# A change to a kernel

A Trainium2 kernel in raw Bass. Each change is traced through the code before it is run; then its result is given, and at the end why.

## The inputs

From the reference program:

~~~python
kernel_name = 'mk_gnn_preln_d2_gnn_r8_59b4fa'
~~~

The reference program's inputs, by name, type and shape:

~~~text
x: float32 [6250, 128]
src: int32 [106250]
dst: int32 [106250]
edge_type_16: int32 [106250]
L0_gnn_W1: float32 [128, 128]
L0_gnn_b1: float32 [128]
L0_gnn_W2: float32 [128, 128]
L0_gnn_b2: float32 [128]
L1_gnn_edge_emb_W: float32 [16, 32]
L1_gnn_msg_W: float32 [128, 160]
L1_gnn_msg_b: float32 [128]
L1_gnn_upd_W: float32 [128, 128]
L1_gnn_upd_b: float32 [128]
L1_gnn_ln_g: float32 [128]
L1_gnn_ln_b: float32 [128]
~~~

## The kernel

This version passes the check below. Parts that the changes do not touch are left out, as marked.

~~~python
import concourse.bass as bass
from concourse import mybir
from contextlib import ExitStack
P = 128
C = 8
GE = C * P
GROUPS_STEP = 4
STEPS_MAIN = 13
BLOCK_C = GROUPS_STEP * C
GROUPS = 2 * STEPS_MAIN * GROUPS_STEP
def gnn_program(nc, N, x, src, dst, first_dst, etype_cols, etype, W1T, b1, W2T, b2, embT, msgWT, msg_b,
                updWT, upd_b, ln_g, ln_b, out):
    fp32 = mybir.dt.float32
    fp16 = mybir.dt.float16
# ... lines 15 to 19 left out
    F = x.shape[1]
    TILES = x.shape[0] // P
    SPILL = 3
    BUCKETS = TILES + SPILL
    ETD, TYPES = embT.shape
    LAYERS = 3
    B = STEPS_MAIN
    FIRST_GROUP = B * GROUPS_STEP
    BLOCK_COLS = (B + 1) * BLOCK_C
    WIN_G, WIN_B = P, 2 * P
    WINDOWS = TILES + 1
    COLS = WINDOWS * P + P
    UNITS = []
    while sum(map(len, UNITS)) < BUCKETS:
        at = sum(map(len, UNITS))
        UNITS.append(range(at, at + (7 if len(UNITS) < 4 else 6)))
    U, J = len(UNITS), 7
    R = 13
    assert sum(map(len, UNITS)) == BUCKETS == 4 * R and U % 2 == 0
    assert N + WIN_G <= COLS and N - 1 + WIN_B <= COLS
    HALVES = ((0, 4), (4, 3))
    STEP = 7
    STEPS = TILES // STEP
    EPS = 1e-5
    K3 = 3
    ctx = ExitStack()
    with ctx:
        def sb(name, shape, dt=fp32):
            return ctx.enter_context(nc.sbuf_tensor(name, shape, dt))
        def sem(name):
            return ctx.enter_context(nc.semaphore(name))
        def sems(name, n):
            return [sem(f"{name}{k}") for k in range(n)]
        tab = [nc.dram_tensor(f"table{k}", (TILES * P, F if k == 2 else K3 * F), fp32 if k == 2 else bf16,
                              kind="Internal").ap() for k in range(LAYERS)]
        tab_v = [t.rearrange("(t p) f -> p t f", p=P) for t in tab]
        src_tab = nc.dram_tensor("src_tab", (B + 1, BUCKETS, P), bf16, kind="Internal").ap()
        type_tab = nc.dram_tensor("type_tab", (B + 1, BUCKETS, P), bf16, kind="Internal").ap()
# ... lines 58 to 62 left out
        src_all = sb("src_all", [P, (GROUPS + 2) * C], i32)
        dst_all = sb("dst_all", [P, GROUPS * C], i32)
        base_all = sb("base_all", [P, GROUPS], i32)
        rel = sb("rel", [P, GROUPS * C])
        far = sb("far", [P, GROUPS * C])
        tile_no = sb("tile_no", [P, BLOCK_COLS], fp16)
# ... lines 69 to 75 stand in the diff
        far_w = sb("far_w", [P, C])
        fb_idx_cols = sb("fb_idx_cols", [P, C], i32)
# ... lines 78 to 85 stand in the diff
        third = sb("third", [P, 1])
        masks = sb("masks", [P, K3])
        ones = sb("ones", [P, P])
        ones_b = sb("ones_b", [P, P], bf16)
        ident = sb("ident", [P, P])
        below = sb("below", [P, P], fp16)
# ... lines 92 to 98 left out
        bias_in = sb("bias_in", [K3, 4, F])
        bias_parts = sb("bias_parts", [K3, 4, F], bf16)
        bias_masks = sb("bias_masks", [K3, K3])
# ... lines 102 to 104 left out
        type_p = sb("type_p", [P, K3, F], bf16)
        type_rows = sb("type_rows", [P, F], bf16)
        idx = [sb(f"idx{s}", [P, C], i32) for s in range(2)]
        rows = [sb(f"rows{s}", [P, C, K3 * F], bf16) for s in range(2)]
# ... lines 109 to 111 left out
        hot_b = [h[:, :, :].rearrange("p c f -> p (c f)").bitcast(bf16)[:, 0:GE].rearrange("p (c f) -> p c f", f=P)
                 for h in hot]
        src_in = [sb(f"src_in{s}", [P, J * P], bf16) for s in range(2)]
        src_hot = [sb(f"src_hot{s}", [P, J * P], bf16) for s in range(2)]
# ... lines 116 to 119 left out
        htab = sb("htab", [P, TILES, K3 * F], bf16)
# ... lines 121 to 128 left out
        def carve(region, at, shape, dt, size):
# ... lines 130 to 132 left out
            a = region[0:shape[0], at // 4:(at + n * size + 3) // 4]
# ... lines 134 to 136 left out
            return a, at + (n * size + 3) // 4 * 4
        def carver(region):
            at = [0]
            def take(shape, dt=fp32, size=4):
                a, at[0] = carve(region, at[0], shape, dt, size)
                return a
            return take
        region_a = sb("region_a", [P, 6300])
        take = carver(region_a)
# ... lines 146 to 153 stand in the diff
        rslot = [take([P, n, F]) for _, n in HALVES]
        oslot = [take([P, n, F]) for _, n in HALVES]
        has_in = [take([K3, n * P], bf16, 2) for _, n in HALVES]
        rinv = [take([P, n * P]) for _, n in HALVES]
        region_b = sb("region_b", [P, 7500])
        take = carver(region_b)
        BC, T = BLOCK_C, TILES
        in_tile = take([P, T, BC], fp16, 2)
        seen = take([P, T, BC], fp16, 2)
        prod = take([P, T, BC], fp16, 2)
        scan_mask = take([P, T, BC], fp16, 2)
        coded = take([P, 2 * BUCKETS, BC], fp16, 2)
        slot_hot = take([P, BC, P], fp16, 2)
# ... lines 167 to 173 stand in the diff
        bias_f = [take([K3, 4, F]) for _ in range(2)]
        bias_p = [take([K3, 4, F], bf16, 2) for _ in range(K3)]
        take = carver(region_b)
        types_in = [take([P, GE], i32) for _ in range(2)]
        types_hot = [take([P, GE], bf16, 2) for _ in range(2)]
        btypes_in = [take([P, J * P], bf16, 2) for _ in range(2)]
        btypes_hot = [take([P, J * P], bf16, 2) for _ in range(2)]
        tile_cols = sb("tile_cols", [P, T], fp16)
        banks = ctx.enter_context(nc.psum_tensor("banks", [P, 8, 512], fp32))
        sum_ps = [banks[:, 0, 2 * s * P:(2 * s + 1) * P] for s in range(2)]
        cnt_ps = [banks[:, 0, (2 * s + 1) * P:(2 * s + 2) * P] for s in range(2)]
        bsum_ps = banks[:, 1, 0:WIN_B]
        bcnt_ps = banks[:, 2, 0:WIN_B]
        before_ps = banks[:, 3, 0:T]
        table_ps = banks[:, 3, 64:64 + 2 * BUCKETS]
        code_T_ps = banks[0:BUCKETS, 3, 256:512]
        pick_ps = [banks[:, 4 + k, 0:K3 * F] for k in range(4)]
        type_ps = banks[:, 2:4, :].rearrange("p b (c f) -> p (b c) f", f=F)
        message_ps = [banks[:, 4 + 2 * s:6 + 2 * s, :].rearrange("p b (t f) -> p (b t) f", f=F) for s in range(2)]
# ... lines 193 to 207 left out
        hot_ready = sems("hot_ready", 4)
# ... lines 209 to 216 left out
        src_loaded = sems("src_loaded", U)
        src_hot_ready = sem("src_hot_ready")
        dst_hot_ready = sem("dst_hot_ready")
        unit_picked = sem("unit_picked")
# ... lines 221 to 226 stand in the diff
        coded_ready = sem("coded_ready")
        table_done = sem("table_done")
        code_f_ready = sem("code_f_ready")
        code_T_done = sem("code_T_done")
# ... lines 231 to 259 left out
        z_ready = sems("z_ready", 2)
        scaled = sems("scaled", 2)
        out_ready = sems("out_ready", 2)
        stored = sems("stored", 2)
# ... lines 264 to 270 stand in the diff
            if peel:
                step(0, True)
            with eng.Fori(1 if peel else 0, n) as i:
                step(i, False)
        class Steps:
            def __init__(self, eng):
                self.eng, self.base, self.n = eng, 0, 0
            def done(self, ins):
                ins.then_inc(dve_step, 1)
                self.n += 1
            def wait(self):
                self.eng.wait_ge(dve_step, self.base + self.n)
# ... lines 283 to 290 left out
        class Count:
            def __init__(self, eng, layer, b, first, own=()):
                self.eng, self.layer, self.b, self.first = eng, layer, b, first
                self.K = b + layer * B
# ... lines 295 to 305 left out
            def unit(self, u, last_step=False, since=0):
                return self(U, u + 1 - (U if last_step else 0) - since * B * U)
# ... lines 308 to 319 left out
        part = lambda k: slice(k * F, (k + 1) * F)
# ... lines 321 to 325 left out
        def _(sp):
            sp.dma_start(src_all[:, 0:GROUPS * C], src).then_inc(edges_in, 16)
            sp.dma_start(src_all[:, GROUPS * C:], src[:, FIRST_GROUP * C:(FIRST_GROUP + 2) * C]).then_inc(edges_in, 16)
# ... lines 329 to 332 left out
            for to, w in ((w1, W1T), (w2, W2T), (wm, msgWT[0:F, :]), (wt, msgWT[F:F + ETD, :]), (wu, updWT)):
                sp.dma_start(to[:, :], w).then_inc(weights_in, 16)
            for k in range(P // TYPES):
                sp.dma_start(emb[:, k, :], embT).then_inc(weights_in, 16)
            for k, b in enumerate((b1, b2, msg_b, upd_b)):
                sp.dma_start(bias_in[:, k, :], b.partition_broadcast(K3)).then_inc(weights_in, 16)
# ... lines 339 to 345 left out
            def load_types(to, g, done):
                sp.dma_start(to, etype[bass.ds(g, 1), 0:1, :].rearrange("a r e -> (a r) e").broadcast_to([P, GE]))\
                    .then_inc(done, 16)
            def store_table(i, layer):
                for h in range(2):
# ... lines 351 to 354 left out
                    sp.dma_start(tab_v[layer][:, tiles(i, h), :], oslot[h] if layer == 2 else htab[:, tiles(i, h), :])\
                        .then_inc(stored[h], 16)
            def load_rinv(i, layer, first=False):
                for h, (_, n) in enumerate(HALVES):
                    if not first:
                        sp.wait_ge(mean_ready[h], i * 2 + layer * 2 * STEPS if layer < 2 else i + 4 * STEPS)
                    sp.dma_start(rinv[h], one_row(rinv_tab)[:, nodes(i, h)].broadcast_to([P, n * P])).then_inc(rinv_loaded[h], 16)
            def load_all_rinv(layer):
                sp.wait_ge(added[4], (layer + 1) * B)
                loop(sp, STEPS, lambda i, first: load_rinv(i, layer, first), peel=True)
            def load_unit(layer, b, u):
                slots = len(UNITS[u]) * P
                for k, (tab_, to) in enumerate(((src_tab, src_in), (type_tab, btypes_in))):
                    if k == 0 or layer == 2:
                        sp.dma_start(to[u % 2][:, 0:slots],
                                     tab_[bass.ds(b, 1), UNITS[u][0]:UNITS[u][-1] + 1, :].rearrange("a t s -> a (t s)")
                                     .broadcast_to([P, slots])).then_inc(src_loaded[u], 16)
            store_codes(0, 1)
            loop(sp, STEPS, lambda i, first: store_table(i, 0))
            for layer in range(LAYERS):
                def step(b, first):
                    c = Count(sp, layer, b, first, [(32, 32)] if layer == 0 else [])
                    for u in range(U):
                        if layer == 0:
                            sp.wait_ge(code_T_stored, c(32, 32))
                        if u >= 2 or not first or layer == 0:
                            if not (c.none and u < 2):
                                sp.wait_ge(src_hot_ready, c.unit(u - 2))
# ... lines 383 to 393 left out
                if layer < 2:
                    for u in range(2):
                        sp.wait_ge(src_hot_ready, (layer + 1) * B * U + u - 1)
# ... lines 397 to 416 left out
            with sp.If(sp.value_load(flag[0:1, 0:1], min_val=0, max_val=P) > 0):
                sp.wait_ge(added[4], LAYERS * B)
# ... lines 419 to 422 left out
                loop(sp, GROUPS, fb_step, peel=True)
# ... lines 424 to 431 left out
            sp.wait_ge(code_T_stored, 32 * (B + 1))
        @block.gpsimd
        def _(pool):
            def iota(to, pattern, base, mult):
                nc.gpsimd.iota(to, pattern, base=base, channel_multiplier=mult,
                               allow_small_or_imprecise_dtypes=True).then_inc(consts, 1)
# ... lines 438 to 444 stand in the diff
            iota(part_i[:, 0:1], [[0, 1]], 0, 1)
            nc.gpsimd.memset(ones_b[:, :], 1.0).then_inc(consts, 1)
            nc.gpsimd.memset(eps[:, :], EPS).then_inc(consts, 1)
            nc.gpsimd.memset(ones[:, :], 1.0).then_inc(consts, 1)
# ... lines 449 to 455 left out
            def clear_sums(layer):
                for i in range(STEPS):
                    for h, (t0, n) in enumerate(HALVES):
# ... lines 459 to 462 left out
            def table_complete(layer):
                for h in range(2):
                    pool.wait_ge(stored[h], 16 * STEPS * (layer + 1))
            def gather(layer, to, cols, done):
                for c in range(C):
                    nc.gpsimd.indirect_dma_start(
                        out=to[:, c, :], out_offset=None, in_=tab[layer],
                        in_offset=bass.IndirectOffsetOnAxis(ap=cols[:, c:c + 1], axis=0)).then_inc(done, 16)
            nc.gpsimd.memset(agg[:, :], 0.0).then_inc(sums_cleared, 1)
            for layer in range(LAYERS):
                to = rows_f if layer == 2 else rows
                def step(b, first):
                    c = Count(pool, layer, b, first)
                    for gi in range(GROUPS_STEP):
# ... lines 477 to 505 left out
        def _(act):
            def normalise(i, h, to, func, inp, k):
                t0, n = HALVES[h]
                for j in range(n):
                    t = bass.ds(i * STEP + (t0 + j), 1)
                    last = nc.scalar.activation(to[h][:, j:j + 1, :], inp(j, t), func,
# ... lines 512 to 517 left out
            def first_parts(i, h, layer, what, value):
                what.then_inc(h_ready[h], 1)
                act.wait_ge(h_ready[h], i * 2 + (layer * 2 * STEPS + 1))
                nc.scalar.activation(htab[:, tiles(i, h), part(0)], value[h], ACT.Copy).then_inc(h_ready[h], 1)
            def second_parts(i, layer):
                for h in range(2):
                    act.wait_ge(rest_h[h], i + (layer * STEPS + 1))
                    nc.scalar.activation(htab[:, tiles(i, h), part(1)], rslot[h], ACT.Copy).then_inc(second_h[h], 1)
# ... lines 526 to 534 left out
            act.wait_ge(consts, CONSTS)
            make_std(1)
            def first_rows(i, first, last):
                for h in range(2):
                    first_parts(i, h, 0, normalise(i, h, hslot, ACT.Relu, x_tiles, 0), hslot)
            table_steps(0, first_rows)
            for layer in range(LAYERS):
                def step(b, first):
                    c = Count(act, layer, b, first, [(U, k - 2 * B * U) for k in range(-1, U + 1)] if layer == 2
                              else [(BUCKETS // R, k) for k in range(BUCKETS // R + 1)])
                    for u in range(U):
                        if layer < 2:
                            for j, t in enumerate(UNITS[u]):
                                act.wait_ge(pick_done[t % R], c.bucket(t))
                                nc.scalar.activation(picked[u % 2][:, j, :], pick_ps[t % 4], ACT.Copy)\
# ... lines 550 to 560 stand in the diff
                            nc.scalar.activation(rows_f[gi % 2], rows_f[gi % 2], ACT.Relu).then_inc(msgs_ready[gi], 1)
                loop(act, B, step, peel=layer != 1)
                if layer == 2:
                    act.wait_ge(far_known, 1)
                    with act.If(act.value_load(flag[0:1, 0:1], min_val=0, max_val=P) > 0):
                        def fb_step(g, first):
                            act.wait_ge(fb_pre, g + 1)
                            nc.scalar.activation(rows_f[0], rows_f[0], ACT.Relu).then_inc(fb_msgs, 1)
                        loop(act, GROUPS, fb_step)
                def layer0_rows(i, first, last):
                    for h in range(2):
                        act.wait_ge(post_done[h], i + 1)
                        first_parts(i, h, 1, nc.scalar.activation(hslot[h], post_ps[h][:, 0:HALVES[h][1], :], ACT.Relu),
                                    hslot)
                def layer1_h(i, first):
                    for h in range(2):
                        if not first:
                            act.wait_ge(tr_done[h], i)
                        normalise(i, h, hslot, ACT.Relu, x_tiles, 1).then_inc(z_ready[h], 1)
                def layer1_rows(i, first, last):
                    if not last:
                        layer1_h(i + 1, False)
                    for h in range(2):
                        act.wait_ge(y_done[h], i + 1)
                        if not first:
                            act.wait_ge(stored[h], i * 16 + 16 * 2 * STEPS)
                        first_parts(i, h, 2, nc.scalar.activation(oslot[h], post_ps[h][:, 0:HALVES[h][1], :], ACT.Copy),
# ... lines 588 to 594 left out
            act.wait_ge(added[4], LAYERS * B)
            def input_again(i, first):
                for h in range(2):
                    if not first:
                        act.wait_ge(post_read[h], i + STEPS)
                    normalise(i, h, hslot, ACT.Relu, x_tiles, 1).then_inc(h_ready[h], 1)
# ... lines 601 to 609 left out
        def _(pe):
            def mm(to, left, right, start=True, stop=True):
                return nc.tensor.matmul(to, left, right, start=start, stop=stop)
            pe.wait_ge(weights_in, WEIGHT_LOADS)
            pe.wait_ge(consts, CONSTS)
            mm(setup_ps[:, 0:F], emb[:, :, :].rearrange("e k t -> e (k t)"), wt[:, :]).then_inc(setup_done, 1)
            def window_sum(layer, s):
                for c in range(C):
                    if layer == 2:
                        last = mm(sum_ps[s], rows_f[s][:, c, :], hot[s][:, c, :], c == 0, c == C - 1)
                        continue
                    for k in range(K3):
                        last = mm(sum_ps[s], rows[s][:, c, part(k)], hot_b[s][:, c, :],
                                  (c, k) == (0, 0), (c, k) == (C - 1, K3 - 1))
                return last
            def window_count(s):
                for c in range(C):
                    mm(cnt_ps[s], ones_b[:, :], hot_b[s][:, c, :], c == 0, c == C - 1)
            def type_rows_of_group(s):
                for c in range(C):
                    last = mm(type_ps[:, c, :], types_hot[s][:, c * P:(c + 1) * P], type_rows[:, :])
                return last
            def sort_before(n, before):
# ... lines 633 to 635 left out
                for c in range(BLOCK_C):
                    last = mm(before_ps, below[:, :], in_tile[:, :, c], c == 0, c == BLOCK_C - 1)
                last.then_inc(before_done, 1)
            def sort_table(n):
                pe.wait_ge(coded_ready, n)
                for c in range(BLOCK_C):
                    last = mm(table_ps, slot_hot[:, c, :], coded[:, :, c], c == 0, c == BLOCK_C - 1)
                last.then_inc(table_done, 1)
            def sort_turn(n):
                pe.wait_ge(consts, CONSTS)
                pe.wait_ge(code_f_ready, n)
                for k in range(2):
                    last = nc.tensor.transpose(code_T_ps[:, k * P:(k + 1) * P], code_f[:, k, :], ident[:, :])
                last.then_inc(code_T_done, 1)
            def pick(layer, c, u, j):
                t, slots = UNITS[u][j], slice(j * P, (j + 1) * P)
                left = src_hot[u % 2][:, slots]
                tile = t if t < TILES else bass.ds(c.first_tile + (t - TILES), 1)
                if layer < 2:
                    return mm(pick_ps[t % 4], left, htab[:, tile, :])
                to = message_ps[u % 2][:, j, :]
                for k in range(K3):
                    mm(to, left, htab[:, tile, part(k)], k == 0, False)
                return mm(to, btypes_hot[u % 2][:, slots], type_rows[:, :], False, True)
            def slot_sum(layer, u, j):
# ... lines 661 to 672 stand in the diff
            sort_turn(1)
            far_n = None
            for layer in range(LAYERS):
                def unit(c, u):
                    if u < U:
                        pe.wait_ge(src_hot_ready, c.unit(u))
                    if u > 0:
                        pe.wait_ge(dst_hot_ready, c.unit(u - 1))
                    if u == 1 and not c.none:
                        pe.wait_ge(added[4], c.before())
                        if layer == 0:
                            pe.wait_ge(counted[4], c.before())
# ... lines 685 to 691 stand in the diff
                        if u > 0:
                            pe.wait_ge(messages_ready, c.unit(u - 1, since=2))
                            for j in range(len(UNITS[u - 1])):
                                last = slot_sum(layer, u - 1, j)
                            last.then_inc(unit_summed, 1)
                        return
                    for j in range(J):
                        if u < U and j < len(UNITS[u]):
                            t = UNITS[u][j]
                            if t >= 4 or not c.none:
                                pe.wait_ge(pick_read[(t - 4) % R], c.bucket(t - 4))
                            pick(layer, c, u, j).then_inc(pick_done[t % R], 1)
                        if u > 0 and j < len(UNITS[u - 1]):
                            t = UNITS[u - 1][j]
                            pe.wait_ge(pick_read[t % R], c.bucket(t))
                            last = slot_sum(layer, u - 1, j)
                    if u > 0:
                        last.then_inc(unit_summed, 1)
                def step(b, first):
                    c = Count(pe, layer, b, first, [
                        [(1, 2), (16 * C, 16 * C)] + [(BUCKETS // R, k) for k in range(BUCKETS // R + 1)],
                        [(16 * C, 16 * C)] + [(BUCKETS // R, k) for k in range(BUCKETS // R + 1)],
                        [(U, k - 2 * B * U) for k in range(-1, U + 1)]][layer])
                    c.first_tile = pe.value_load(first_tile[0:1, bass.ds(b * GROUPS_STEP, 1)], min_val=0,
                                                 max_val=TILES - SPILL)
                    for u in range(U):
                        gi = GROUP_AFTER.index(u) if u in GROUP_AFTER else None
                        unit(c, u)
# ... lines 720 to 733 left out
                        pe.wait_ge(hot_ready[gi], c.here())
# ... lines 735 to 752 left out
                if layer == 0:
                    pe.wait_ge(far_ready, 1)
                    mm(setup_ps[0:1, F:F + 1], far_one[:, 0:1], ones[:, 0:1]).then_inc(setup_done, 1)
                    pe.wait_ge(far_known, 1)
                    far_n = pe.value_load(flag[0:1, 0:1], min_val=0, max_val=P)
                with pe.If(far_n > 0):
                    def fb_group(g, first):
# ... lines 760 to 762 left out
                        def fb_window(w, first):
                            if layer == 2:
                                pe.wait_ge(fb_msgs, g + 1)
                            else:
                                pe.wait_ge(fb_gathered, g * (16 * C) + 16 * C * (layer * GROUPS + 1))
# ... lines 768 to 773 left out
                def node_products(h, left, weight, bias, bias_left):
                    for j in range(HALVES[h][1]):
                        at = slice(j * P, (j + 1) * P)
                        mm(post_ps[h][:, j, :], left[h][:, at], weight[:, :], True, False)
                        last = mm(post_ps[h][:, j, :], bias_left(h, at), bias_parts[:, bias, :], False, True)
# ... lines 779 to 792 left out
                if layer == 1:
                    def source_part(i, first):
                        for h, (_, n) in enumerate(HALVES):
# ... lines 796 to 798 left out
                            for j in range(n):
                                last = nc.tensor.transpose(tr_ps[h][:, j * P:(j + 1) * P], hslot[h][:, j, :], ident[:, :])
                            last.then_inc(tr_done[h], 1)
                        for h in range(2):
# ... lines 803 to 805 left out
                            node_products(h, mean_T, wm, 2, lambda h, at: ones_b[0:K3, :]).then_inc(y_done[h], 1)
                    loop(pe, STEPS, source_part, peel=True)
        @block.vector
        def _(dve):
            steps = Steps(dve)
            V = nc.vector
            def chained(*instructions):
                for make in instructions:
                    steps.done(make())
                    steps.wait()
            def tile_stats(source, i, h):
                t0, n = HALVES[h]
                for j in range(n):
                    t = bass.ds(i * STEP + (t0 + j), 1)
                    last = V.bn_stats(stats[:, t, :], source[:, t, :])
                return last
            def mean_and_var():
                steps.wait()
# ... lines 824 to 826 left out
                steps.wait()
# ... lines 828 to 830 left out
                steps.wait()
# ... lines 832 to 838 left out
            def rests(i, layer, value, first=False):
                for h in range(2):
# ... lines 841 to 843 left out
                    V.tensor_tensor(rslot[h], value[h], htab[:, tiles(i, h), part(0)], ALU.subtract).then_inc(rest_h[h], 1)
# ... lines 845 to 860 left out
            def split_over_partitions(value, p0, p1, p2, f0, f1, mask, to):
                chained(lambda: V.tensor_copy(p0, value),
                        lambda: V.tensor_tensor(f0, value, p0, ALU.subtract),
                        lambda: V.tensor_copy(p1, f0),
                        lambda: V.tensor_tensor(p2, f0, p1, ALU.subtract),
# ... lines 866 to 868 left out
                return V.scalar_tensor_tensor(out=to, in0=p2, scalar=mask[:, 2:3], in1=f1, op0=ALU.mult, op1=ALU.add)
# ... lines 870 to 874 left out
            steps.done(V.tensor_tensor(per_group(rel), per_group(dst_all),
                                       base_all[:, :].unsqueeze(2).broadcast_to([P, GROUPS, C]), ALU.subtract))
# ... lines 877 to 879 left out
            block_src, block_rel = src_all[:, 0:BLOCK_COLS], rel[:, 0:BLOCK_COLS]
            chained(lambda: V.tensor_single_scalar(first_tile[:, :], base_all[:, :], 7, op=ALU.arith_shift_right),
# ... lines 882 to 889 left out
                    lambda: V.scalar_tensor_tensor(out=float_c, in0=block_rel, scalar=float(WIN_B - 1), in1=float_c,
                                                   op0=ALU.is_le, op1=ALU.mult),
                    lambda: V.scalar_tensor_tensor(out=codes[:, 1, :], in0=block_rel, scalar=1.0, in1=float_c,
                                                   op0=ALU.add, op1=ALU.mult),
# ... lines 894 to 899 stand in the diff
                    .then_inc(in_tile_ready, 1)
            def sort_scan(n):
                dve.wait_ge(in_tile_ready, n)
                steps.done(V.tensor_tensor_scan(flat(seen), flat(scan_mask), flat(in_tile), 0.0, ALU.mult, ALU.add))
            def sort_before_tiles(n):
                dve.wait_ge(before_done, n)
                steps.wait()
                chained(lambda: V.tensor_tensor(prod, seen, before_ps.unsqueeze(2).broadcast_to([P, T, BC]), ALU.add))
                steps.done(V.tensor_tensor(prod, prod, in_tile, ALU.mult))
            def sort_ranks(b):
                steps.wait()
                chained(lambda: V.tensor_reduce(out=rank1[:, bass.ds(b * BC, BC)], in_=prod.rearrange("p t c -> p c t"),
# ... lines 912 to 919 stand in the diff
                    steps.wait()
                    steps.done(V.scalar_tensor_tensor(out=spill, in0=rank, scalar=float(2 * P), in1=beyond,
                                                      op0=ALU.is_le, op1=ALU.mult))
# ... lines 923 to 929 stand in the diff
                for at, m, code, tiles_of in ((k * BUCKETS, T, split_codes[0], in_tile),
                                              (k * BUCKETS + T, SPILL, split_codes[1], in_tile[:, bass.ds(own, SPILL), :])):
# ... lines 932 to 944 stand in the diff
                V.tensor_copy(code_f, code_i[:, M:3 * M].rearrange("p (k t) -> p k t", k=2)).then_inc(code_f_ready, 1)
            def sort_turned(b, n, stored_before):
                dve.wait_ge(code_T_done, n)
                if stored_before is not None:
# ... lines 949 to 954 stand in the diff
            for i in range(STEPS):
                for h in range(2):
                    steps.done(tile_stats(xres, i, h))
            mean_and_var()
# ... lines 959 to 981 left out
            for k in range(K3):
                steps.done(V.tensor_single_scalar(masks[:, k:k + 1], third[:, :], float(k), op=ALU.is_equal))
# ... lines 984 to 987 left out
            def make_hot(layer, s, cols):
                to = hot[s][:, :, :] if layer == 2 else hot_b[s]
                return V.tensor_tensor(to, (columns if layer == 2 else columns_b)[:, :].unsqueeze(1).broadcast_to([P, C, P]),
                                       cols.unsqueeze(2).broadcast_to([P, C, P]), ALU.is_equal)
# ... lines 992 to 994 left out
            for layer in range(LAYERS):
# ... lines 996 to 1005 left out
                def group_add(gi, b, count, before):
                    dve.wait_ge(summed[gi], count)
                    window_add(gi, b * GROUPS_STEP + (FIRST_GROUP + gi), WIN_G, sum_ps[gi % 2], cnt_ps[gi % 2], before)
                def last_adds(b, count, unit):
                    group_add(3, b, count, count)
                    dve.wait_ge(unit_summed, unit)
                    window_add(4, b * GROUPS_STEP, WIN_B, bsum_ps, bcnt_ps, count)
                cleared_at = 2 if layer == 0 else 2 + layer * (2 * STEPS + 1)
                def main(b, first):
                    c = Count(dve, layer, b, first, [(16, 16), (16 * C, 16 * C)] + [
                        [(1, 2), (32, 32)] + [(BUCKETS // R, k) for k in range(BUCKETS // R + 1)],
                        [(BUCKETS // R, k) for k in range(BUCKETS // R + 1)],
                        [(32, 32 - 2 * B * 16)] + [(U, k - 2 * B * U) for k in range(-1, U + 1)]][layer])
                    def source_hot(u):
                        dve.wait_ge(src_loaded[u], c.here(16) if layer < 2 else c(32, 32 - 2 * B * 16))
                        s, m = u % 2, len(UNITS[u])
                        if layer == 2 and not (first and u < 2):
                            dve.wait_ge(unit_picked, c.unit(u - 2, since=2))
                        elif layer < 2 and not (c.none and u < 2):
                            t = UNITS[u - 2][-1] - (0 if u >= 2 else BUCKETS)
                            dve.wait_ge(pick_done[t % R], c.bucket(t))
                        if layer == 2:
                            V.tensor_scalar(btypes_hot[s][:, 0:m * P], btypes_in[s][:, 0:m * P], type_no[:, 0:1], None,
                                            ALU.is_equal)
                        V.tensor_scalar(src_hot[s][:, 0:m * P], src_in[s][:, 0:m * P], part_no[:, 0:1], None, ALU.is_equal)\
                            .then_inc(src_hot_ready, 1)
# ... lines 1032 to 1047 stand in the diff
                                dve.wait_ge(types_done[(gi + 2) % 4], b if gi < 2 else b + 1)
                            make_types_hot(gi % 2).then_inc(types_hot_ready[gi], 1)
                    def group_rows(gi):
                        g = b * GROUPS_STEP + (FIRST_GROUP + gi)
                        dve.wait_ge(gathered[gi], c.here(16 * C))
                        V.tensor_copy(idx[gi % 2][:, :], src_all[:, bass.ds((g + 2) * C, C)])\
                            .then_inc(idx_ready[(gi + 2) % 4], 1)
# ... lines 1055 to 1060 stand in the diff
                            source_hot(u + 1)
                        if u in GROUP_HOT and (layer == 2 or u > 0):
                            group_hot(GROUP_HOT.index(u))
                        destination_hot(u)
                        if u == 0 and not first:
                            last_adds(b - 1, c.before(), c.unit(U - 1, last_step=True))
                        if u == 0 and layer < 2:
                            group_hot(0)
                        if layer == 0:
# ... lines 1070 to 1077 left out
                                sort_ranks(b + 1)
                                own = sort_codes(b + 1, 0)
                            elif u == 4:
                                sort_codes(b + 1, 1, own)
                            elif u == 6:
# ... lines 1083 to 1090 stand in the diff
                                dve.wait_ge(sums_cleared, cleared_at)
                            group_add(gi, b, c.here(), None if c.none and gi == 0 else c.before() if gi == 0 else c.here())
                rows_at = GROUP_HOT if layer == 2 else GROUP_AFTER
                if layer == 0:
                    steps.loop(B, SORT_STEPS, main, peel=True)
                else:
                    loop(dve, B, main, peel=True)
                if layer == 0:
                    mask = region_b[:, 0:GROUPS * C]
                    spare = region_b[:, GROUPS * C:GROUPS * C + B * BC]
                    halves = ((slice(0, B * BC), WIN_B), (slice(B * BC, GROUPS * C), WIN_G))
                    steps.wait()
                    chained(lambda: V.tensor_single_scalar(mask, rel[:, :], 0.0, op=ALU.is_lt))
                    for at, size in halves:
                        steps.done(V.scalar_tensor_tensor(out=far[:, at], in0=rel[:, at], scalar=float(size - 1),
                                                          in1=mask[:, at], op0=ALU.is_gt, op1=ALU.max))
                    steps.wait()
# ... lines 1108 to 1110 left out
                    chained(lambda: V.scalar_tensor_tensor(out=far[:, at], in0=rank1[:, at], scalar=float(2 * P),
                                                           in1=far[:, at], op0=ALU.is_gt, op1=ALU.max),
                            lambda: V.tensor_tensor(own, in_block(tile_no).rearrange("p (g c) -> p g c", c=C),
                                                    first_tile[:, 0:B * GROUPS_STEP].unsqueeze(2)
                                                    .broadcast_to([P, B * GROUPS_STEP, C]), ALU.subtract),
                            lambda: V.tensor_single_scalar(spare, mask[:, at], 0.0, op=ALU.is_lt),
                            lambda: V.scalar_tensor_tensor(out=spare, in0=mask[:, at], scalar=float(SPILL - 1), in1=spare,
                                                           op0=ALU.is_gt, op1=ALU.max),
                            lambda: V.scalar_tensor_tensor(out=spare, in0=rank1[:, at], scalar=float(P), in1=spare,
# ... lines 1120 to 1127 left out
                dve.wait_ge(added[4], (layer + 1) * B)
                dve.wait_ge(counted[4], B)
# ... lines 1130 to 1134 left out
                with dve.If(far_n > 0):
                    ADDS = 3 * WINDOWS + 1
                    def fb_group(g, first):
                        V.tensor_copy(fb_idx_cols[:, :], src_all[:, bass.ds(g * C, C)]).then_inc(fb_idx, 1)
# ... lines 1139 to 1141 left out
                        dve.wait_ge(fb_gathered, g * (16 * C) + 16 * C * (layer * GROUPS + 1))
# ... lines 1143 to 1145 left out
                        V.tensor_copy(far_w[:, :], far[:, bass.ds(g * C, C)]).then_inc(fb_added, 1)
                        def fb_window(w, first):
                            at = g * WINDOWS + w + (layer * FB_ALL + 1)
                            dve.wait_ge(fb_added, g * ADDS + w * 3 + (layer * ADDS * GROUPS + 1))
                            make_hot(layer, 0, far_w[:, :]).then_inc(fb_hot, 1)
                            dve.wait_ge(fb_hot, at)
                            V.tensor_single_scalar(far_w[:, :], far_w[:, :], float(-P), op=ALU.add).then_inc(fb_added, 1)
# ... lines 1153 to 1161 left out
                    dve.wait_ge(fb_added, (layer + 1) * ADDS * GROUPS)
                if layer == 0:
# ... lines 1164 to 1167 left out
                    steps.wait()
                    steps.done(split_over_partitions(bias_in[:, :, :], *bias_p, *bias_f, bias_masks,
                                                     bias_parts[:, :, :]))
                    steps.wait()
# ... lines 1172 to 1176 left out
                def means(i, first):
                    for h in range(2):
# ... lines 1179 to 1185 left out
                        if layer < 2:
                            V.tensor_single_scalar(has_in[h], rinv[h][0:K3, :], 0.0, op=ALU.is_gt).then_inc(mean_ready[h], 1)
                def residual(i):
                    to = xres if layer == 1 else hres
# ... lines 1190 to 1228 left out
def kernel(**inputs):
# ... lines 1230 to 1234 left out
    N, F = a["x"].shape
# ... lines 1236 to 1267 left out
~~~

## The check

Each version is built for the chip and then run in the instruction-level simulator with its race detector on. The run must end, and the outputs must be finite and agree with the reference within bounds. A version can fail by a data race, a semaphore race, a deadlock, NaN or inf, wrong values, a read of memory that it has not written, or a refusal by the build. The simulator fills memory that was never written with NaN and refuses most reads of bytes that still belong to an earlier tile.

## Change 1, to the kernel above

~~~diff
--- before.py
+++ after.py
@@ -69,7 +69,7 @@
         codes = sb("codes", [P, 2, BLOCK_COLS], fp16)
         first_tile = sb("first_tile", [P, GROUPS], i32)
         rank1 = sb("rank1", [P, BLOCK_COLS])
-        slot_dst = sb("slot_dst", [P, (B + 1) * BUCKETS])
+        slot_dst = sb("slot_dst", [P, (B + 1) * BUCKETS, 2], bf16)
         far_max = sb("far_max", [P, 1])
         far_one = sb("far_one", [P, 1])
         flag = sb("flag", [1, 1], i32)
@@ -78,8 +78,8 @@
         columns = sb("columns", [P, P])
         columns_b = sb("columns_b", [P, P], bf16)
         columns1_b = sb("columns1_b", [P, WIN_B], bf16)
-        columns1 = sb("columns1", [P, WIN_B])
         columns1_h = sb("columns1_h", [P, P], fp16)
+        rel_pairs = sb("rel_pairs", [P, (GROUPS - B * GROUPS_STEP) * C, 2], bf16)
         part_no = sb("part_no", [P, 1])
         part_i = sb("part_i", [P, 2], i32)
         type_no = sb("type_no", [P, 1])
@@ -146,8 +146,10 @@
         dst_hot = [take([P, J, WIN_B], bf16, 2) for _ in range(2)]
         picked = [take([P, J, K3 * F], bf16, 2) for _ in range(2)]
         take = carver(region_a)
-        dst_hot_f = [take([P, J, WIN_B]) for _ in range(2)]
-        messages = [take([P, J, F]) for _ in range(2)]
+        for _ in range(2):
+            take([P, J, WIN_B], bf16, 2)
+        message_parts = [take([P, J, K3 * F], bf16, 2) for _ in range(2)]
+        message_rest = [take([P, J, F]) for _ in range(2)]
         take = carver(region_a)
         mean_T = [take([P, n * P]) for _, n in HALVES]
         hslot = [take([P, n, F]) for _, n in HALVES]
@@ -167,7 +169,8 @@
         code_i = take([P, 3 * BUCKETS], i32)
         code_f = take([P, 2, BUCKETS])
         code_T = take([BUCKETS, 2 * P], bf16, 2)
-        sort_small = take([P, 4, BC])
+        sort_small = take([P, 3, BC])
+        slot_pairs = take([P, BC, 2], fp16, 2)
         split_codes = [take([P, 2, BC], fp16, 2) for _ in range(2)]
         take = carver(region_b)
         take([P, 4000])
@@ -221,6 +224,9 @@
         unit_summed = sem("unit_summed")
         pick_done = sems("pick_done", R)
         pick_read = sems("pick_read", R)
+        first_parts_ready = sem("first_parts_ready")
+        message_rests = sem("message_rests")
+        second_parts_ready = sem("second_parts_ready")
         messages_ready = sem("messages_ready")
         in_tile_ready = sem("in_tile_ready")
         before_done = sem("before_done")
@@ -264,7 +270,7 @@
         out_stored = sems("out_stored", 2)
         EDGE_LOADS = 5 * 16
         WEIGHT_LOADS = (11 + P // TYPES) * 16
-        CONSTS = 13
+        CONSTS = 12
         FB_ALL = GROUPS * WINDOWS
         block = ctx.enter_context(nc.Block())
         def loop(eng, n, step, peel=False):
@@ -438,7 +444,6 @@
             iota(columns[:, :], [[1, P]], 0, 0)
             iota(columns_b[:, :], [[1, P]], 0, 0)
             iota(columns1_b[:, :], [[1, WIN_B]], 1, 0)
-            iota(columns1[:, :], [[1, WIN_B]], 1, 0)
             iota(columns1_h[:, :], [[1, P]], 1, 0)
             iota(tile_cols[:, :], [[1, T]], 0, 0)
             iota(part_no[:, :], [[0, 1]], 0, 1)
@@ -550,11 +555,17 @@
                                     .then_inc(pick_read[t % R], 1)
                             continue
                         act.wait_ge(unit_picked, c.unit(u, since=2))
+                        if first and u == 0:
+                            for h in range(2):
+                                act.wait_ge(stored[h], 16 * STEPS * LAYERS)
                         if not (first and u < 2):
                             act.wait_ge(unit_summed, c.unit(u - 2))
                         m = len(UNITS[u])
-                        nc.scalar.activation(messages[u % 2][:, 0:m, :], message_ps[u % 2][:, 0:m, :], ACT.Relu)\
-                            .then_inc(messages_ready, 1)
+                        nc.scalar.activation(message_parts[u % 2][:, 0:m, part(0)], message_ps[u % 2][:, 0:m, :], ACT.Relu)\
+                            .then_inc(first_parts_ready, 1)
+                        act.wait_ge(message_rests, c.unit(u, since=2))
+                        nc.scalar.activation(message_parts[u % 2][:, 0:m, part(1)], message_rest[u % 2][:, 0:m, :], ACT.Copy)\
+                            .then_inc(second_parts_ready, 1)
                         if u in GROUP_HOT:
                             gi = GROUP_HOT.index(u)
                             act.wait_ge(pre_ready[gi], b + 1)
@@ -661,12 +672,14 @@
                 t = UNITS[u][j]
                 begin, end = t == 0, t == BUCKETS - 1
                 if layer == 2:
-                    return mm(bsum_ps, messages[u % 2][:, j, :], dst_hot_f[u % 2][:, j, :], begin, end)
+                    parts = message_parts[u % 2]
+                else:
+                    parts = picked[u % 2]
                 right = dst_hot[u % 2][:, j, :]
                 if layer == 0:
                     mm(bcnt_ps, ones_b[:, :], right, begin, end)
                 for k in range(K3):
-                    last = mm(bsum_ps, picked[u % 2][:, j, part(k)], right, begin and k == 0, end and k == K3 - 1)
+                    last = mm(bsum_ps, parts[:, j, part(k)], right, begin and k == 0, end and k == K3 - 1)
                 return last
             sort_before(1, None)
             sort_table(1)
@@ -685,7 +698,7 @@
                     if layer == 2:
                         if u < U:
                             if not (c.first and u < 2):
-                                pe.wait_ge(messages_ready, c.unit(u - 2, since=2))
+                                pe.wait_ge(message_rests, c.unit(u - 2, since=2))
                             for j in range(len(UNITS[u])):
                                 last = pick(layer, c, u, j)
                             last.then_inc(unit_picked, 1)
@@ -894,6 +907,10 @@
                     lambda: V.memset(scan_mask, 1.0),
                     lambda: V.memset(scan_mask[:, :, 0:1], 0.0))
             flat = lambda a: a.rearrange("p t c -> p (t c)")
+            def equal_pairs(to, numbers, pairs, n, size):
+                twos = lambda a: a.rearrange("p i (k two) -> p i k two", two=2)
+                return V.tensor_tensor(twos(to), twos(numbers.unsqueeze(1).broadcast_to([P, n, size])),
+                                       pairs.unsqueeze(2).broadcast_to([P, n, size // 2, 2]), ALU.is_equal)
             def sort_tiles(b):
                 V.tensor_tensor(in_tile, tile_cols[:, :].unsqueeze(2).broadcast_to([P, T, BC]),
                                 tile_no[:, bass.ds(b * BC, BC)].unsqueeze(1).broadcast_to([P, T, BC]), ALU.is_equal)\
@@ -912,8 +929,9 @@
                                                 axis=AX.X, op=ALU.add))
             def sort_codes(b, k, own=None):
                 rank = rank1[:, bass.ds(b * BC, BC)]
-                near, beyond, spill, slot = (sort_small[:, i, :] for i in range(4))
+                near, beyond, spill = (sort_small[:, i, :] for i in range(3))
                 two = lambda a: a.unsqueeze(1).broadcast_to([P, 2, BC])
+                pair = lambda a: a.unsqueeze(2).broadcast_to([P, BC, 2])
                 if k == 0:
                     steps.done(V.tensor_single_scalar(near, rank, float(P), op=ALU.is_le))
                     steps.done(V.tensor_single_scalar(beyond, rank, float(P), op=ALU.is_gt))
@@ -923,7 +941,7 @@
                     steps.done(V.tensor_tensor(split_codes[0], codes[:, :, bass.ds(b * BC, BC)], two(near), ALU.mult))
                     steps.wait()
                     steps.done(V.tensor_tensor(split_codes[1], codes[:, :, bass.ds(b * BC, BC)], two(spill), ALU.mult))
-                    steps.done(V.scalar_tensor_tensor(out=slot, in0=spill, scalar=float(-P), in1=rank,
+                    steps.done(V.scalar_tensor_tensor(out=slot_pairs, in0=pair(spill), scalar=float(-P), in1=pair(rank),
                                                       op0=ALU.mult, op1=ALU.add))
                     steps.wait()
                     own = dve.value_load(first_tile[0:1, bass.ds(b * GROUPS_STEP, 1)], min_val=0, max_val=TILES - SPILL)
@@ -932,13 +950,13 @@
                     V.tensor_tensor(coded[:, at:at + m, :], tiles_of,
                                     code[:, k, :].unsqueeze(1).broadcast_to([P, m, BC]), ALU.mult)
                 if k == 1:
-                    V.tensor_tensor(slot_hot, columns1_h[:, :].unsqueeze(1).broadcast_to([P, BC, P]),
-                                    slot.unsqueeze(2).broadcast_to([P, BC, P]), ALU.is_equal).then_inc(coded_ready, 1)
+                    equal_pairs(slot_hot, columns1_h[:, :], slot_pairs, BC, P).then_inc(coded_ready, 1)
                 return own
             def sort_slots(b, n):
                 dve.wait_ge(table_done, n)
                 M = BUCKETS
-                steps.done(V.tensor_copy(slot_dst[:, bass.ds(b * M, M)], table_ps[:, M:2 * M]))
+                steps.done(V.tensor_copy(slot_dst[:, bass.ds(b * M, M), :],
+                                         table_ps[:, M:2 * M].unsqueeze(2).broadcast_to([P, M, 2])))
                 chained(lambda: V.tensor_copy(code_i[:, 0:M], table_ps[:, 0:M]),
                         lambda: V.tensor_single_scalar(code_i[:, M:2 * M], code_i[:, 0:M], P - 1, op=ALU.bitwise_and),
                         lambda: V.tensor_single_scalar(code_i[:, 2 * M:3 * M], code_i[:, 0:M], 7, op=ALU.arith_shift_right))
@@ -949,6 +967,9 @@
                     dve.wait_ge(code_T_stored, stored_before)
                 V.tensor_copy(code_T, code_T_ps).then_inc(code_T_ready, 1)
             SORT_STEPS = 1 + 3 + 6 + 4
+            steps.wait()
+            V.tensor_copy(rel_pairs[:, :, :], rel[:, B * BLOCK_C:].unsqueeze(2).broadcast_to(
+                [P, (GROUPS - B * GROUPS_STEP) * C, 2]))
             dve.wait_ge(consts, CONSTS)
             sort_tiles(0)
             dve.wait_ge(x_in, 16)
@@ -1032,16 +1053,20 @@
                     def destination_hot(u):
                         if not (c.none and u < 2):
                             dve.wait_ge(unit_summed, c.unit(u - 2))
-                        to, numbers = (dst_hot_f, columns1) if layer == 2 else (dst_hot, columns1_b)
-                        for j, t in enumerate(UNITS[u]):
-                            last = V.tensor_scalar(to[u % 2][:, j, :], numbers[:, :],
-                                                   slot_dst[:, bass.ds(b * BUCKETS + t, 1)], None, ALU.is_equal)
-                        last.then_inc(dst_hot_ready, 1)
+                        m = len(UNITS[u])
+                        equal_pairs(dst_hot[u % 2][:, 0:m, :], columns1_b[:, :],
+                                    slot_dst[:, bass.ds(b * BUCKETS + UNITS[u][0], m), :], m, WIN_B)\
+                            .then_inc(dst_hot_ready, 1)
                     def group_hot(gi):
                         g = b * GROUPS_STEP + (FIRST_GROUP + gi)
                         if not (c.none and gi < 2):
                             dve.wait_ge(summed[(gi + 2) % 4], c.before() if gi < 2 else c.here())
-                        make_hot(layer, gi % 2, rel[:, bass.ds(g * C, C)]).then_inc(hot_ready[gi], 1)
+                        if layer == 2:
+                            make_hot(layer, gi % 2, rel[:, bass.ds(g * C, C)]).then_inc(hot_ready[gi], 1)
+                        else:
+                            equal_pairs(hot_b[gi % 2], columns_b[:, :],
+                                        rel_pairs[:, bass.ds((b * GROUPS_STEP + gi) * C, C), :], C, P)\
+                                .then_inc(hot_ready[gi], 1)
                         if layer == 2:
                             dve.wait_ge(types_loaded[gi], b * 16 + 16)
                             if gi > 1 or not first:
@@ -1055,6 +1080,17 @@
                         if layer == 2:
                             dve.wait_ge(types_done[gi], b + 1)
                             V.tensor_tensor(rows_f[gi % 2], type_ps, rows_f[gi % 2], ALU.add).then_inc(pre_ready[gi], 1)
+                    def message_rest_of(u):
+                        dve.wait_ge(first_parts_ready, c.unit(u, since=2))
+                        m = len(UNITS[u])
+                        V.scalar_tensor_tensor(out=message_rest[u % 2][:, 0:m, :], in0=message_ps[u % 2][:, 0:m, :], scalar=0.0,
+                                               in1=message_parts[u % 2][:, 0:m, part(0)], op0=ALU.max,
+                                               op1=ALU.subtract).then_inc(message_rests, 1)
+                    def third_message_part(u):
+                        dve.wait_ge(second_parts_ready, c.unit(u, since=2))
+                        m = len(UNITS[u])
+                        V.tensor_tensor(message_parts[u % 2][:, 0:m, part(2)], message_rest[u % 2][:, 0:m, :],
+                                        message_parts[u % 2][:, 0:m, part(1)], ALU.subtract).then_inc(messages_ready, 1)
                     source_hot(0)
                     for u in range(U):
                         if u + 1 < U:
@@ -1083,8 +1119,12 @@
                                 sort_slots(b + 1, n)
                             elif u == 7:
                                 sort_turned(b + 1, n, c(32, 32))
+                        if layer == 2:
+                            message_rest_of(u)
                         if u in rows_at:
                             group_rows(rows_at.index(u))
+                        if layer == 2:
+                            third_message_part(u)
                         if u - 1 in GROUP_AFTER[:3]:
                             gi = GROUP_AFTER.index(u - 1)
                             if first and gi == 0:
~~~

### Trace

1. Hunks in order.
   - `slot_dst`: fp32 to bf16 pairs.
   - `columns1` goes, `rel_pairs` comes.
   - `region_a`, layer 2: `dst_hot_f`/`messages` become two placeholder takes, `message_parts` and `message_rest`.
   - `sort_small` drops to 3 rows, plus `slot_pairs`.
   - Three semaphores are added. `CONSTS` 13 to 12, one iota removed.
   - ACT, layer 2: a wait on `stored`, the part 0 write, a wait on `message_rests`, the part 1 write.
   - PE: `slot_sum` uses three bf16 parts in every layer; the pick wait moves to `message_rests`.
   - DVE: `equal_pairs`, the `slot_pairs` and `slot_dst` writes, the `rel_pairs` copy, `destination_hot`, `group_hot`, and two new message functions.

2. Constants. R=13 gives BUCKETS=52 and TILES=49. UNITS has sizes 7,7,7,7,6,6,6,6, so U=8 and STEPS=7. `bsum_ps` has 128 partitions and takes F of them, so F=128.

3. `region_a` holds 6300*4 = 25200 bytes. The placeholders take 2*7*256*2 = 7168, the same bytes as `dst_hot`. `message_parts` takes 2*7*384*2 = 10752, ending at 17920. `message_rest` takes 2*7*128*4 = 7168, ending at 25088. It fits with 112 bytes left. The `region_b` change is neutral: one fp32 row of 32 is 128 bytes, and `slot_pairs` is 32*2*2 = 128. `slot_dst` stays at 728*4 bytes. `rel_pairs` adds 1664 and `columns1` frees 1024, a growth of 640; the total cannot be formed.

4. Overlaps with the third carve: mean_T 0-3584, hslot to 7168, rslot to 10752, oslot to 14336, has_in to 16128, rinv to 19712. Can ACT overwrite `oslot` while the layer-2 table is still being stored? ACT's `message_parts[0]` covers 7168-12544. The added `act.wait_ge(stored[h], 16 * STEPS * LAYERS)` asks for 336. Each of three tables adds 16*7 = 112 per half, so 336 is the full total, and the SBUF reads have ended. The layer-2 loop is peeled (`peel=layer != 1`), so `first` is true there.

5. `rslot` is also read by DVE. ACT's first write waits for `unit_picked`, which follows `src_hot_ready` from a later DVE instruction. The Trainium skill gives the VectorE queue as strict FIFO, and that increment fires on completion. `has_in`, read by PE, comes before PE's own picks, since matmuls complete in program order. `message_rest[0]` overlaps `rinv`, which DVE consumed after `rinv_loaded` and before its `src_hot_ready` increment, which leads through PE's `unit_picked` and ACT to `first_parts_ready`, for which DVE waits before it writes. After layer 2, reloads wait for `added[4]`, which follows `unit_summed`, `messages_ready` and all message reads.

6. Values. `slot_dst` holds rel+1, at most 256, exact in bf16. `columns1_b` runs 1..256, exact. Can `rel` in bf16 round into the window 0..127? Integers to 256 are exact and rounding is monotone, so outside values stay outside. `slot_pairs` in fp16 is exact to 2048 and larger ranks stay large, so none meets 1..128.

7. `rel_pairs` indices. The copy takes `rel[:, 416:]` of 832 columns, 416 of them. `group_hot` reads at (b*4+gi)*8; `rel` used (b*4+52+gi)*8, exactly 416 more. The last is (48+3)*8+8 = 416, in bounds. `rel` is complete at the added `steps.wait()`. The copy has no increment of its own. `sort_tiles(0)` follows on the same FIFO with `in_tile_ready`, and `sort_scan` waits for it, so the copy has finished long before `group_hot`.

8. `equal_pairs` shapes: to [P,n,size/2,2]; numbers [P,n,size] split the same way; pairs [P,n,1,2] broadcast. For a 7-bucket unit that is [128,7,128,2]; for `hot_b` [128,8,64,2]; for `slot_hot` [128,32,64,2]. Is a third free dimension legal? The skill page on DVE operands gives tensor_tensor-type layouts three 3-D patterns, and the partition count is carried separately, so three free dimensions fit. All operands are in SBUF and start at partition 0.

9. `sort_codes`: `slot_pairs` is written with k=0, followed by `steps.wait()`, and read at k=1. One `steps.done` replaces one, and `slot_dst` keeps its one, so `SORT_STEPS` holds. `CONSTS` loses exactly the iota removed.

10. Message chain for unit u. ACT writes part 0 as Relu. DVE waits `first_parts_ready` and computes max(x,0) - part0 from one PSUM input. ACT waits `message_rests` and writes part 1. DVE waits `second_parts_ready` and writes part 2, and PE waits `messages_ready`. Each bf16 residue carries 8 bits, so three hold the fp32 value. In `slot_sum` the start flag stands on t=0, k=0 only and the stop on t=51, k=2.

11. PSUM collisions: `message_ps[s]` occupies banks 4,5 or 6,7. ACT and DVE read one pair strictly after each other. PE's picks for u+2 wait for `message_rests` of u, which follows both reads. ACT on u+1 uses the other pair.

12. SBUF reuse: ACT writes `message_parts[u%2]` after `unit_summed` of u-2. DVE rewrites `message_rest[u%2]` after `second_parts_ready` of u-2, and its own third-part read precedes `messages_ready`, PE, `unit_summed`, ACT, `first_parts_ready`.

13. Counter forms: `unit(u, since=2)` gives b*8+u+1. For b=0: 1..8; b=6: 49..56; b=12: 97..104, one increment per unit. The Count lists cover k from -1 to 8, and u-2 gives k=-1 at the least.

14. Deadlock? DVE in unit u needs ACT part 0, hence PE picks u. These need `src_hot_ready` u (issued in DVE iteration u-1, or before the loop), `dst_hot_ready` u-1, `message_rests` u-2, and PE past slot sums u-2, hence DVE's third part u-2. All are earlier. At u=0 of a later step, `last_adds` precedes `message_rest_of(0)`, so PE's u=1 wait for `added[4]` is met. Its `unit_summed` for unit 7 needs nothing later than the third part of unit 7 in the previous step.

15. Group rows lie between `message_rest_of(u)` and `third_message_part(u)`, and wait for `types_done[gi]`. If PE made those type rows only after slot sum u, a cycle would close. PE's placement, lines 720 to 733, is left out. ACT's order (messages of u, then `pre_ready[gi]` at `GROUP_HOT`) suits DVE's: ACT needs only `message_rests` first, and DVE needs `second_parts_ready` later. No printed line places the type rows late.

16. Weighing: no fault closes on the printed lines. The riskiest access is ACT's write of `message_parts` over `oslot`, closed by the wait for `stored` at 336. The remaining doubt is the hidden place of the type matmuls in step 15. The forecast is a pass.

Verdict before the run: it passes the check (chance of passing: 82 in 100).

### Result

The version passed the check. It also gave the right result on a Trainium2 chip.

## Why change 1 passed

A near version failed with a data race:

~~~text
RaceCondition: Single-core race (core 0)
WRITE(region_a) without proper synchronization with prior op READ(region_a) that updates stored0 to 336, but this WRITE only waited on stored0 >= 320. The prior op is SDMA packets on HWDGE queue of SP (qSPDynamicHW) engines 0,1,2,3,4,5,6,7,8,9,10,11,12,13,14,15 (#337 on engine 0).
[cut]
~~~

From that version to this one:

~~~diff
--- before.py
+++ after.py
@@ -556,4 +556,7 @@
                             continue
                         act.wait_ge(unit_picked, c.unit(u, since=2))
+                        if first and u == 0:
+                            for h in range(2):
+                                act.wait_ge(stored[h], 16 * STEPS * LAYERS)
                         if not (first and u < 2):
                             act.wait_ge(unit_summed, c.unit(u - 2))
~~~

`message_parts` now lies where the layer-2 table store still reads. `oslot` occupies bytes 10752 to 14336 of `region_a`: `oslot[0]` ends at 12800. `message_parts[0]` occupies 7168 to 12544 and `message_parts[1]` 12544 to 17920. The old `messages` began at 14336, past `oslot`.

`store_table` sends `oslot[h]` to DRAM for layer 2, raising `stored[h]` by 16 per step: three tables of 7 steps give 336. Without the added lines, ACT's last wait on it is `act.wait_ge(stored[h], i * 16 + 16 * 2 * STEPS)`, which is 320 at i=6. That leaves the last store unwaited, exactly the message's "updates stored0 to 336" against "only waited on stored0 >= 320". The message does not name the write; likely it is ACT's part-0 write of unit 0. The added `act.wait_ge(stored[h], 16 * STEPS * LAYERS)` asks for 336 on both halves before that write. The peeled layer-2 loop makes `first` true there, and later ACT writes follow in its queue. DVE's part-2 writes follow ACT through `second_parts_ready`.

The rule, from the message, is that an engine's write to bytes an SP DMA reads needs a wait that covers that DMA's completion. The DMA skill page agrees: only the full 16 proves completion.

The trace in hindsight. The forecast was right. Step 4 decided it, with the correct 336 and the correct overlap, though it named only `message_parts[0]`; `message_parts[1]` also crosses `oslot`, from 12544 to 14336, and the same wait covers it. No value in the trace is false. Step 2's F=128 holds: `type_ps` must give C=8 blocks of F from two banks of 512. Step 15 left open whether the type rows come late enough to close a cycle, in left-out lines; the pass settles that no deadlock arose. Step 5's use of `rinv` and `has_in`, and step 13's counter arithmetic, also rested on left-out lines; the run met no race there.

To carry over. When a buffer carved from a shared region moves, recompute its byte range against every other carving, and check that its first writer waits for the total count of the last DMA still reading those bytes, not the count before it.
